# A change to a kernel

A Trainium2 kernel in raw Bass. Each change is traced through the code before it is run; then its result is given, and at the end why.

## The inputs

From the reference program:

~~~python
kernel_name = 'mk_xattn_seq_d4_seqx_r4_5b8101'
~~~

The reference program's inputs, by name, type and shape:

~~~text
x: float32 [32, 128, 256]
ctx_1024: float32 [32, 128, 256]
mask_SxS2_ik0: int32 [128, 128]
mask_Bx1x1xS2_if1: int32 [32, 1, 1, 128]
L0_xattn_Wq1: float32 [16, 256, 16]
L0_xattn_Wk1: float32 [16, 256, 16]
L0_xattn_Wv1: float32 [16, 256, 16]
L0_xattn_Wq2: float32 [16, 256, 16]
L0_xattn_Wk2: float32 [16, 256, 16]
L0_xattn_Wv2: float32 [16, 256, 16]
L0_xattn_ln1_g: float32 [256]
L0_xattn_ln1_b: float32 [256]
L0_xattn_ln2_g: float32 [256]
L0_xattn_ln2_b: float32 [256]
L0_xattn_ln3_g: float32 [256]
L0_xattn_ln3_b: float32 [256]
L0_xattn_fc1_w: float32 [256, 256]
L0_xattn_fc1_b: float32 [256]
L0_xattn_fc2_w: float32 [256, 256]
L0_xattn_fc2_b: float32 [256]
L1_xattn_self_wq: float32 [256, 256]
L1_xattn_self_bq: float32 [256]
L1_xattn_self_wk: float32 [256, 256]
L1_xattn_self_bk: float32 [256]
L1_xattn_self_wv: float32 [256, 256]
L1_xattn_self_bv: float32 [256]
L1_xattn_self_wo: float32 [256, 256]
L1_xattn_self_bo: float32 [256]
L1_xattn_cross_wq: float32 [256, 256]
L1_xattn_cross_bq: float32 [256]
L1_xattn_cross_wk: float32 [256, 256]
L1_xattn_cross_bk: float32 [256]
L1_xattn_cross_wv: float32 [256, 256]
L1_xattn_cross_bv: float32 [256]
L1_xattn_cross_wo: float32 [256, 256]
L1_xattn_cross_bo: float32 [256]
L1_xattn_ff_w1: float32 [256, 1024]
L1_xattn_ff_b1: float32 [1024]
L1_xattn_ff_w2: float32 [1024, 256]
L1_xattn_ff_b2: float32 [256]
L1_xattn_n1_g: float32 [256]
L1_xattn_n1_b: float32 [256]
L1_xattn_n2_g: float32 [256]
L1_xattn_n2_b: float32 [256]
L1_xattn_n3_g: float32 [256]
L1_xattn_n3_b: float32 [256]
L2_xattn_Wq: float32 [256, 1024]
L2_xattn_bq: float32 [1024]
L2_xattn_Wk: float32 [256, 1024]
L2_xattn_bk: float32 [1024]
L2_xattn_Wv: float32 [256, 1024]
L2_xattn_bv: float32 [1024]
L2_xattn_Wo: float32 [1024, 256]
L2_xattn_bo: float32 [256]
L2_xattn_gamma: float32 [256]
L2_xattn_beta: float32 [256]
L3_xattn_W_qkv: float32 [768, 256]
L3_xattn_b_qkv: float32 [768]
L3_xattn_W_o: float32 [256, 256]
L3_xattn_b_o: float32 [256]
L3_xattn_ln_gamma: float32 [256]
L3_xattn_ln_beta: float32 [256]
~~~

## The kernel

This version passes the check below. Parts that the changes do not touch are left out, as marked.

~~~python
from contextlib import ExitStack
import numpy as np
import concourse.bass as bass
from concourse import mybir
ALU = mybir.AluOpType
ACT = mybir.ActivationFunctionType
AX_X = mybir.AxisListType.X
F32 = mybir.dt.float32
F32R = mybir.dt.float32r
BF16 = mybir.dt.bfloat16
I32 = mybir.dt.int32
P = 128
BATCH, SEQ, D, HEADS = 32, 128, 256, 16
KC = D // P
DK, DK2 = 16, 64
FF0, FF1 = 256, 1024
STREAMS = 4
ROUNDS = BATCH // STREAMS
ATTS = 6
HU = HEADS // 2
UNITS = ATTS * STREAMS * 2
BIG = 2.0 ** 100
EPS = 1e-5
WIDE = 4
MASKED_BY_LENGTH = (0, 1)
WEIGHTS = [("q0", D), ("k0", D), ("v0", D), ("q1", D), ("k1", D), ("v1", D), ("f0", FF0), ("g0", D),
           ("q2", D), ("k2", D), ("v2", D), ("o2", D), ("q3", D), ("k3", D), ("v3", D), ("o3", D),
           ("f1", FF1), ("g1", D), ("q4", HEADS * DK2), ("k4", HEADS * DK2), ("v4", HEADS * DK2), ("o4", D),
           ("q5", D), ("k5", D), ("v5", D), ("o5", D)]
W_ROWS = {"g1": FF1, "o4": HEADS * DK2}
COLUMN_BIASES = [("f0", FF0), ("q2", D), ("k2", D), ("q3", D), ("k3", D), ("f1", FF1),
                 ("q4", HEADS * DK2), ("k4", HEADS * DK2), ("v4", HEADS * DK2), ("q5", D), ("k5", D)]
ROWS = [("ln0g", D), ("ln0b", D), ("ln1g", D), ("ln1b", D), ("lnfg", D), ("lnfb", D), ("g0", D),
        ("v2", D), ("o2", D), ("ln2g", D), ("ln2b", D), ("v3", D), ("o3", D), ("ln3g", D), ("ln3b", D),
        ("g1", D), ("lnhg", D), ("lnhb", D), ("o4", D), ("ln4g", D), ("ln4b", D),
        ("v5", D), ("o5", D), ("ln5g", D), ("ln5b", D)]
ROWS_EARLY = 7
def offsets(parts, width=lambda n: n):
    at, out = 0, {}
    for name, n in parts:
        out[name] = at
        at += width(n)
    return out, at
W_AT, W_COLS = {}, 0
for _name, _n in WEIGHTS:
    W_AT[_name] = W_COLS
    W_COLS += W_ROWS.get(_name, D) // P * _n
CB_AT, CB_COLS = offsets(COLUMN_BIASES, lambda n: n // P)
ROW_AT, ROW_COLS = offsets(ROWS)
CONSTS = [("ident", P), ("causal", P), ("khead", 4), ("qhead", HU), ("iota", P)]
C_AT, C_COLS = offsets(CONSTS)
LN_OF = {("att", 0): "ln0", ("att", 1): "ln1", ("ff", 1): "lnf", ("att", 2): "ln2", ("att", 3): "ln3",
         ("ff", 3): "lnh", ("att", 4): "ln4", ("att", 5): "ln5"}
XT_AFTER = [None, ("att", 0), ("att", 1), ("ff", 1), ("att", 2), ("att", 3), ("ff", 3), ("att", 4)]
XT_FOR_ATT = [0, 1, 3, 4, 6, 7]
def make_order():
    extra = {}
    def put(step, slot, *item):
        extra.setdefault((step, slot), []).append(item)
    plan = {
        -1: [(4, 0, "XT", 0), (4, 0, "CT"), (5, 0, "K"), (5, 1, "Q"), (6, 1, "L", 0), (7, 1, "L", 1), (7, 0, "V")],
        0: [(3, 0, "E1"), (4, 0, "XT", 1), (4, 0, "CM"), (5, 0, "K"), (5, 1, "Q"), (6, 1, "L", 0), (7, 1, "L", 1),
            (7, 0, "V")],
        1: [(3, 0, "E1"), (4, 0, "XT", 2), (4, 2, "F1", 0), (5, 0, "F2"), (6, 0, "XT", 3), (6, 1, "K"), (6, 2, "Q"),
            (7, 0, "V")],
        2: [(3, 0, "E1"), (3, 1, "E2"), (3, 2, "E3"), (5, 0, "K"), (5, 1, "XT", 4), (6, 0, "Q"), (7, 0, "V")],
        3: [(3, 0, "E1"), (3, 1, "E2"), (3, 2, "E3"), (4, 1, "XT", 5), (4, 2, "F1", 0), (4, 2, "F1", 1), (5, 1, "F2"),
            (5, 2, "K", 0), (6, 0, "K", 1), (6, 1, "XT", 6), (6, 2, "Q", 0), (6, 2, "Q", 1), (7, 0, "V", 0),
            (7, 1, "V", 1)],
        4: [(3, 0, "E3"), (5, 0, "K"), (5, 1, "XT", 7), (6, 0, "Q"), (7, 0, "V")],
        5: [(3, 0, "E1"), (3, 1, "E2"), (3, 2, "E3")],
    }
    for s in range(STREAMS):
        for a, pieces in plan.items():
            for step, slot, kind, *c in pieces:
                b = a + (kind in ("K", "Q", "V", "L"))
                put(8 * a + 2 * s + step, slot, kind, *((s,) if kind in ("CT", "CM") else (c[0], s) if kind == "XT"
                    else (b, s, c[0] if c else 0)))
    out = []
    for n in range(-4, UNITS + 4):
        live = lambda m: 0 <= m < UNITS
        out.append(("STEP", n))
        out += [("T", n - 1, 0), ("T", n - 1, 1)] * live(n - 1)
        out += extra.pop((n, 0), [])
        out += [("A", n)] * live(n)
        out += [("S", n + 1)] * live(n + 1)
        out += [("PV", n - 1, 0)] * live(n - 1)
        out += extra.pop((n, 1), [])
        out += [("PV", n - 1, 1)] * live(n - 1)
        out += extra.pop((n, 2), [])
    assert not extra, extra
    return out
ORDER = make_order()
def is_norm(it):
    return it[0] == "E1" and it[1] in (0, 1) or it[0] in ("E3", "F2")
def make_dve_pool_order():
    def in_turn(rest):
        norms = [it for it, _ in rest if is_norm(it)]
        others = [r for r in rest if not is_norm(r[0])]
        first = [(norms[0], "rest"), *others, (norms[0], "end")] if norms else others
        return first + [(it, part) for it in norms[1:] for part in ("rest", "end")]
    out, rest = [], []
    for it in ORDER:
        kind = it[0]
        if kind == "STEP":
            out, rest = out + in_turn(rest), []
        elif kind == "S":
            out, rest = out + [(it, "first")] + in_turn(rest), []
        elif kind == "A":
            rest.append((it, "rest"))
        else:
            out.append((it, "first"))
            rest.append((it, "rest"))
    return out + in_turn(rest)
DVE_POOL_ORDER = make_dve_pool_order()
BY_ACT = {"T", "XT", "CT", "CM", "Q", "E2", "F1"}
BY_DVE = {"K", "V", "L", "E1", "E3", "F2"}
def unit(n):
    return n // (2 * STREAMS), n // 2 % STREAMS, n % 2
def norms():
    out = []
    for it in ORDER:
        if is_norm(it):
            out.append(("ff" if it[0] == "F2" else "att", it[1], it[2]))
    return out
def xb_pieces():
    after = {("ff", 1): "o2", ("att", 2): "o3", ("ff", 3): "o4", ("att", 4): "o5", ("att", 1): "g0", ("att", 3): "g1"}
    return [(after[n[:2]], n[2]) for n in norms() if n[:2] in after], after
INDEX = {
    "tile": [it for it in ORDER if it[0] in BY_ACT | BY_DVE],
    "tile_act": [it for it in ORDER if it[0] in BY_ACT],
    "tile_dve": [it for it in ORDER if it[0] in BY_DVE],
    "unit": [it[1] for it in ORDER if it[0] == "S"],
    "half": [it[1:] for it in ORDER if it[0] == "PV"],
    "ctx": [it[1] for it in ORDER if it[0] == "PV" and it[2] == 1 and (it[1] % 2 == 1 or unit(it[1])[0] == WIDE)],
    "e1": [it[1:] for it in ORDER if it[0] == "E1"],
    "residual": [it[1:3] for it in ORDER if it[0] == "E1" and it[1] in (0, 1)],
    "norm": norms(),
    "xb": xb_pieces()[0],
    "length": [it[1:] for it in ORDER if it[0] == "L"],
    "k_narrow": [it[1:3] for it in ORDER if it[0] == "K" and it[1] != WIDE],
    "q_narrow": [it[1:3] for it in ORDER if it[0] == "Q" and it[1] != WIDE],
    "q0": [it[1:3] for it in ORDER if it[0] == "Q" and it[1] in MASKED_BY_LENGTH],
    "stream": list(range(STREAMS)),
    "wide": [n for n in range(UNITS) if unit(n)[0] == WIDE],
}
COUNT = {k: len(v) for k, v in INDEX.items()}
AT = {k: {key: i for i, key in enumerate(v)} for k, v in INDEX.items()}
XB_AFTER = xb_pieces()[1]
def build(nc, x, ctx_in, mask_ss, mask_bs, weights, col_bias, row_vec, consts, out):
    with ExitStack() as stack:
        def sb(name, shape, dt=F32):
            return stack.enter_context(nc.sbuf_tensor(name, shape, dt))
        def sem(name):
            return stack.enter_context(nc.semaphore(name))
        W = sb("W", [P, W_COLS])
        RV = sb("RV", [P, ROW_COLS])
        CB = sb("CB", [P, CB_COLS])
        ident = sb("ident", [P, P])
        half = sb("half", [P, 1])
        ident_b = sb("ident_b", [P, P], BF16)
        causal_b = sb("causal_b", [P, P], BF16)
        khead = sb("khead", [P, 4])
        qhead = sb("qhead", [P, HU])
        iota = sb("iota", [HU, P])
        ones_b = sb("ones_b", [64, P], BF16)
        mask_ss_b = sb("mask_ss_b", [P, P], BF16)
        per_stream = lambda name, shape, dt=F32: [sb(f"{name}{s}", shape, dt) for s in range(STREAMS)]
        per_pair = lambda name, shape, dt=F32: [sb(f"{name}{i}", shape, dt) for i in range(2)]
        x_in, c_in = per_stream("x_in", [P, D]), per_stream("c_in", [P, D])
        X, XB = per_stream("X", [P, D]), per_stream("XB", [P, D])
        XT, CT = per_stream("XT", [P, D]), per_stream("CT", [P, D])
        seen0, seen1 = per_stream("seen0_", [P, 1]), per_stream("seen1_", [P, 1])
        mask_rows_i, mask_rows_b = per_pair("mask_bs_i", [64, P], I32), per_pair("mask_bs_b", [64, P], BF16)
        mask_row = [slice(32 * (s % 2), 32 * (s % 2) + 1) for s in range(STREAMS)]
        mask_bs_i = [mask_rows_i[s // 2][mask_row[s], :] for s in range(STREAMS)]
        mask_bs_b = [mask_rows_b[s // 2][mask_row[s], :] for s in range(STREAMS)]
        def wide_and_parts(name, cols, parts):
            offset = nc.sbuf_base
            return sb(name, [P, cols]), [nc.alloc_sbuf_tensor_at(part, [P, n], F32R, offset=offset + 4 * at)[:, :]
                                         for part, at, n in parts]
        QT, KT, Qall, Qhigh, Qlow, Kspread = [], [], [], [], [], []
        for i in range(2):
            q, parts = wide_and_parts(f"QT{i}", 8 * P, [(f"Qhigh{i}_0", 0, D), (f"Qhigh{i}_1", D, D), (f"Qlow{i}", 2 * D, D)])
            QT, Qall, Qhigh, Qlow = QT + [q], Qall + [q[:, 3 * D:4 * D]], Qhigh + [parts[0:2]], Qlow + [parts[2]]
            k, parts = wide_and_parts(f"KT{i}", 2 * 8 * P, [(f"Kspread{i}_{u}", u * 8 * P, 8 * P) for u in range(2)])
            KT, Kspread = KT + [k], Kspread + [parts]
        Kall, Kparts = sb("Kall", [P, D]), [sb(f"Kparts{u}", [P, D]) for u in range(2)]
        V16, V64 = per_pair("V16_", [P, HEADS, 32]), per_pair("V64_", [P, HEADS * DK2])
        OT, O, OnT = per_pair("OT", [P, 8 * P]), per_pair("O", [P, D]), per_pair("OnT", [P, D])
        KTp, CmT = [v[:, 0:D] for v in V64], [v[:, D:2 * D] for v in V64]
        LB = [v[0:HU, 2 * D:2 * D + HU * P // 2].bitcast(BF16) for v in V64]
        q0 = per_pair("q0_", [P, 2, HU])
        rsum = per_pair("rsum", [P, HEADS])
        Pr = per_pair("Pr", [P, HU * P])
        PT = per_pair("PT", [P, 4 * P])
        nmax = per_pair("nmax", [P, HU])
        wsum, wrec = per_pair("wsum", [P, HU]), per_pair("wrec", [P, HU])
        stats, mv, rstd, xc = sb("stats", [P, 6]), sb("mv", [P, 2]), per_pair("rstd", [P, 1]), sb("xc", [P, D])
        ne, cnt, crec, lval, lrow = (per_pair("ne", [HU, P]), sb("cnt", [HU, 1]), sb("crec", [HU, 1]), sb("lval", [HU, 1]),
                                     sb("lrow", [HU, P], BF16))
        absmax = sb("absmax", [P, 1])
        ps = lambda name, n: stack.enter_context(nc.psum_tensor(name, [P, n], F32))
        SC = [ps("SC0", 1024), ps("SC1", 1024)]
        OTp = ps("OTp", 512)
        M = [ps(f"M{i}", 512) for i in range(3)]
        w_in = {name: sem(f"w_{name}") for name, _ in WEIGHTS}
        rows_in, rows_late_in, cols_in, consts_in, masks_in = (sem("rows_in"), sem("rows_late_in"), sem("cols_in"),
                                                               sem("consts_in"), sem("masks_in"))
        m_loaded, mask_done = [sem(f"m_loaded{s}") for s in range(STREAMS)], sem("mask_done")
        x_loaded, c_loaded, stored = ([sem(f"x_loaded{s}") for s in range(STREAMS)],
                                      [sem(f"c_loaded{s}") for s in range(STREAMS)],
                                      [sem(f"stored{s}") for s in range(STREAMS)])
        ready_dve, ready_act = sem("ready_dve"), sem("ready_act")
        cols_scaled = sem("cols_scaled")
        scores = sem("scores")
        context = sem("context")
        tile_full = sem("tile_full")
        tile_act = sem("tile_act")
        tile_dve = sem("tile_dve")
        probs = sem("probs")
        context_out = sem("context_out")
        maxima = sem("maxima")
        q_high, q_low, q_twice = sem("q_high"), sem("q_low"), sem("q_twice")
        k_high, k_low, k_spread = sem("k_high"), sem("k_low"), sem("k_spread")
        q0_done = sem("q0_done")
        len_cnt, len_rec, len_val, len_row, len_mask = (sem("len_cnt"), sem("len_rec"),
                                                                sem("len_val"), sem("len_row"), sem("len_mask"))
        recip_done, recip_masked = sem("recip_done"), sem("recip_masked")
        summed, stats_done, var_done, eps_done, centred, normed = (
            sem("summed"), sem("stats_done"), sem("var_done"), sem("eps_done"), sem("centred"), sem("normed"))
        rstd_done, xb_half, xb_done = sem("rstd_done"), sem("xb_half"), sem("xb_done")
        abs0, seen0_done, abs1, seen1_done, cm_done = (sem("abs0"), sem("seen0_done"), sem("abs1"), sem("seen1_done"),
                                                       sem("cm_done"))
        wide_sum, wide_rec, wide_norm = sem("wide_sum"), sem("wide_rec"), sem("wide_norm")
        def weight(name, k, a, b):
            n = dict(WEIGHTS)[name]
            return W[:, W_AT[name] + k * n + a:W_AT[name] + k * n + b]
        def row(name, n=D, at=0):
            return RV[:, ROW_AT[name] + at:ROW_AT[name] + at + n]
        from_one = (tile_act, probs, context_out, tile_dve, k_low, k_spread, len_mask)
        def waiter(eng, r):
            def wait(s, kind, key):
                eng.wait_ge(s, r * COUNT[kind] + (AT[kind][key] + 1 + (s in from_one)))
            def wait_nth(s, kind, i):
                assert s in from_one
                eng.wait_ge(s, r * COUNT[kind] + (max(i + 1, 0) + 1))
            return wait, wait_nth
        def tile_of(it):
            return M[AT["tile"][it] % len(M)]
        def width(a):
            return DK2 if a == WIDE else DK
        block = stack.enter_context(nc.Block())
        @block.sync
        def _(sp):
            def load(r, s):
                sp.dma_start(x_in[s][:, :], x[r * STREAMS + s, :, :]).then_inc(x_loaded[s], 16)
                sp.dma_start(c_in[s][:, :], ctx_in[r * STREAMS + s, :, :]).then_inc(c_loaded[s], 16)
                sp.dma_start(mask_bs_i[s], mask_bs[bass.ds(r * STREAMS + s, 1), :]).then_inc(m_loaded[s], 16)
            def load_weight(name):
                rows, n = W_ROWS.get(name, D), dict(WEIGHTS)[name]
                dst = W[:, W_AT[name]:W_AT[name] + rows // P * n].rearrange("p (k n) -> p k n", n=n)
                sp.dma_start(dst, weights[name].rearrange("(k p) n -> p k n", p=P)).then_inc(w_in[name], 16)
            for s in range(STREAMS):
                sp.sem_inc(stored[s], 16)
            sp.dma_start(Pr[0][:, 0:C_COLS], consts[:, :]).then_inc(consts_in, 16)
            load(0, 0)
            for name in ("k0", "q0", "v0"):
                load_weight(name)
            for s in range(1, STREAMS):
                load(0, s)
            early = ROW_AT[ROWS[ROWS_EARLY][0]]
            sp.dma_start(RV[:, 0:early], row_vec[0:1, 0:early].to_broadcast([P, early])).then_inc(rows_in, 16)
            sp.dma_start(CB[:, :], col_bias[:, :]).then_inc(cols_in, 16)
            sp.dma_start(PT[0][:, 0:P].bitcast(I32), mask_ss[:, :]).then_inc(masks_in, 16)
            for name, _n in WEIGHTS[3:8]:
                load_weight(name)
            sp.dma_start(RV[:, early:ROW_COLS],
                         row_vec[0:1, early:ROW_COLS].to_broadcast([P, ROW_COLS - early])).then_inc(rows_late_in, 16)
            for name, _n in WEIGHTS[8:]:
                load_weight(name)
            def store(r, s):
                value = sp.to_reg(r * COUNT["norm"] + (AT["norm"][("att", 5, s)] + 1))
                sp.wait_ge(consts_in, 16)
                sp.wait_ge(normed, value)
                sp.dma_start(out[r * STREAMS + s, :, :], X[s][:, :]).then_inc(stored[s], 16)
            with sp.Fori(1, ROUNDS) as r:
                for s in range(STREAMS):
                    value = sp.to_reg((r - 1) * STREAMS + (s + 1))
                    sp.wait_ge(consts_in, 16)
                    sp.wait_ge(cm_done, value)
                    load(r, s)
                for s in range(STREAMS):
                    store(r - 1, s)
            for s in range(STREAMS):
                store(ROUNDS - 1, s)
            for s in range(STREAMS):
                sp.wait_ge(stored[s], 16 * ROUNDS + 16)
        @block.tensor
        def _(pe):
            pe.wait_ge(ready_act, 1)
            pe.wait_ge(ready_dve, 1)
            with pe.Fori(0, ROUNDS) as r:
                wait, wait_nth = waiter(pe, r)
                def free_tile(it):
                    i = AT["tile"][it]
                    if i >= len(M):
                        old = INDEX["tile"][i - len(M)]
                        if old[0] in BY_ACT:
                            wait(tile_act, "tile_act", old)
                        else:
                            wait(tile_dve, "tile_dve", old)
                    else:
                        wait_nth(tile_act, "tile_act", -1)
                        wait_nth(tile_dve, "tile_dve", -1)
                def product(dst, lhsTs, rhss):
                    for k, (a, b) in enumerate(zip(lhsTs, rhss)):
                        last = pe.matmul(dst, a, b, start=(k == 0), stop=(k == len(lhsTs) - 1))
                    return last
                def turn(dst, src, n):
                    for i in range(n):
                        last = pe.transpose(dst[:, i * P:(i + 1) * P], src[:, i * P:(i + 1) * P], ident[:, :])
                    return last
                def by_weight(it, name, src, tiles, first=0):
                    pe.wait_ge(w_in[name], 16)
                    for j in range(tiles):
                        m = (first + j) * P
                        last = product(tile_of(it)[:, j * P:(j + 1) * P],
                                       [weight(name, k, m, m + P) for k in range(KC)],
                                       [src[:, k * P:(k + 1) * P] for k in range(KC)])
                    last.then_inc(tile_full, 1)
                def by_tokens(it, name, src, n, at=0, chunks=KC):
                    pe.wait_ge(w_in[name], 16)
                    product(tile_of(it)[:, 0:n], [src[:, k * P:(k + 1) * P] for k in range(chunks)],
                            [weight(name, k, at, at + n) for k in range(chunks)]).then_inc(tile_full, 1)
                for it in ORDER:
                    kind = it[0]
                    if kind in BY_ACT | BY_DVE:
                        free_tile(it)
                    if kind == "XT":
                        j, s = it[1:]
                        if j == 0:
# ... lines 343 to 348 left out
                    elif kind == "CT":
                        s = it[1]
                        pe.wait_ge(c_loaded[s], r * 16 + 16)
                        turn(tile_of(it), c_in[s], KC).then_inc(tile_full, 1)
                    elif kind == "CM":
                        s = it[1]
                        wait(cm_done, "stream", s)
                        turn(tile_of(it), O[s % 2], KC).then_inc(tile_full, 1)
                    elif kind in ("K", "V"):
                        _, a, s, c = it
                        if a in (0, 2):
                            wait(tile_act, "tile_act", ("XT", XT_FOR_ATT[a], s))
                            src = XT[s]
                        elif a == 1:
                            wait(tile_act, "tile_act", ("CM", s))
                            src = CmT[s % 2]
                        else:
# ... lines 366 to 371 left out
                    elif kind == "Q":
                        _, a, s, c = it
                        wait(tile_act, "tile_act", ("XT", XT_FOR_ATT[a], s))
                        by_weight(it, f"q{a}", XT[s], 4 if a == WIDE else 2, 4 * c)
                    elif kind == "L":
                        _, a, s, c = it
                        wait(q0_done, "q0", (a, s))
                        wait(tile_dve, "tile_dve", ("K", a, s, 0))
                        pe.matmul(tile_of(it)[0:HU, 0:P], q0[s % 2][:, c, :], KTp[s % 2][:, c * P:(c + 1) * P],
                                  start=True, stop=True).then_inc(tile_full, 1)
                    elif kind == "S":
                        n = it[1]
# ... lines 384 to 386 left out
                        if a == WIDE:
                            wait(tile_act, "tile_act", ("Q", a, s, c))
                            wait(tile_dve, "tile_dve", ("K", a, s, c))
                            for j in range(HU):
                                rows, cols = 64 * (j % 2), (4 * c + j // 2) * P
                                at = (4 * (j % 2) + j // 2) * P
                                last = pe.matmul(sc[:, at:at + P], q[rows:rows + 64, cols:cols + P],
                                                 k[rows:rows + 64, cols:cols + P], start=True, stop=True,
                                                 skip_group_check=True)
                            last.then_inc(scores, 1)
                            continue
# ... lines 398 to 402 left out
                        for u in range(2):
# ... lines 404 to 408 left out
                            if a == 0:
                                terms.append((ident_b[:, :], heads(causal_b[:, :])))
                            if a in MASKED_BY_LENGTH:
                                terms.append((ones_b[0:HU, :], LB[c][:, u * 512:(u + 1) * 512]))
                            if a == 2:
                                terms.append((ident_b[:, :], heads(mask_ss_b[:, :])))
                            if a == 3:
                                wait(mask_done, "stream", s)
                                terms.append((ones_b[mask_row[s], :], heads(mask_bs_b[s])))
                            last = product(sc[:, u * 512:(u + 1) * 512], *zip(*terms))
                        last.then_inc(scores, 1)
# ... lines 420 to 426 left out
                    elif kind == "PV":
                        _, n, u = it
                        a, s, c = unit(n)
                        wait(tile_act, "tile_act", ("T", n, u))
                        if c == 0 and u == 0 or a == WIDE:
                            if n == 0:
                                wait_nth(context_out, "ctx", -1)
                            else:
                                before = [m for m in INDEX["ctx"] if m < n][-1]
                                wait(context_out, "ctx", before)
                        if n % 2 == 0 and u == 0 or a == WIDE:
                            wait(tile_dve, "tile_dve", ("V", a, s, c if a == WIDE else 0))
                        for e in range(4):
                            rhs = PT[u][:, e * P:(e + 1) * P]
                            if a == WIDE:
                                h = HU * c + 2 * e + u
                                last = pe.matmul(OTp[64 * u:64 * u + 64, e * P:(e + 1) * P],
                                                 V64[s % 2][:, h * DK2:(h + 1) * DK2],
                                                 rhs, start=True, stop=True, skip_group_check=True)
                            else:
                                h = HU * c + 4 * u + e
                                cols = (2 * c + u) * P
                                last = pe.matmul(OTp[32 * e:32 * e + 32, cols:cols + P], V16[s % 2][:, h, :], rhs,
                                                 start=True, stop=True, skip_group_check=True)
                        last.then_inc(context, 1)
                    elif kind == "E1":
                        _, a, s, _c = it
                        wait(context_out, "ctx", 8 * a + 2 * s + 1)
                        turn(tile_of(it), OT[s % 2], 4).then_inc(tile_full, 1)
                    elif kind == "E2":
                        _, a, s, _c = it
                        wait(tile_dve, "tile_dve", ("E1", a, s, 0))
                        turn(tile_of(it), O[s % 2], KC).then_inc(tile_full, 1)
                    elif kind == "E3":
# ... lines 461 to 467 left out
                    elif kind == "F1":
                        _, a, s, c = it
                        wait(tile_act, "tile_act", ("XT", 2 if a == 1 else 5, s))
                        if a == 1:
                            by_weight(it, "f0", XT[s], FF0 // P)
                        else:
                            by_weight(it, "f1", XT[s], 4, 4 * c)
                    elif kind == "F2":
                        _, a, s, _c = it
# ... lines 477 to 479 left out
        def _(act):
# ... lines 481 to 490 left out
            with act.Fori(0, ROUNDS) as r:
                wait, wait_nth = waiter(act, r)
                for it in ORDER:
                    kind = it[0]
                    if kind in BY_ACT:
                        wait(tile_full, "tile", it)
                    if kind == "XT":
                        s = it[2]
                        act.activation(XT[s][:, :], tile_of(it)[:, 0:D], ACT.Copy).then_inc(tile_act, 1)
                    elif kind == "CT":
                        act.activation(CT[it[1]][:, :], tile_of(it)[:, 0:D], ACT.Copy).then_inc(tile_act, 1)
                    elif kind == "CM":
                        act.activation(CmT[it[1] % 2], tile_of(it)[:, 0:D], ACT.Copy).then_inc(tile_act, 1)
                    elif kind == "E2":
# ... lines 505 to 549 left out
                    elif kind == "T":
                        act.activation(PT[it[2]][:, :], tile_of(it)[:, :], ACT.Copy).then_inc(tile_act, 1)
                    elif kind == "PV" and it[2] == 1 and it[1] in AT["ctx"]:
                        n = it[1]
                        a, s, c = unit(n)
# ... lines 555 to 564 left out
        def _(dve):
# ... lines 566 to 586 left out
            with dve.Fori(0, ROUNDS) as r:
# ... lines 588 to 601 left out
                def norm_end(what, a, s):
                    key, i = (what, a, s), AT["norm"][(what, a, s)] % 2
                    name = LN_OF[(what, a)]
                    wait(centred, "norm", key)
                    wait(rstd_done, "norm", key)
                    if (what, a) == ("att", 0):
                        dve.wait_ge(stored[s], r * 16 + 16)
                    dve.scalar_tensor_tensor(out=X[s][:, :], in0=xc[:, :], scalar=rstd[i][:, 0:1],
                                             in1=row(name + "b"), op0=ALU.mult, op1=ALU.add).then_inc(normed, 1)
                def e1_rest(it):
                    _, a, s, _c = it
                    wait(tile_dve, "tile_dve", it)
                    dve.tensor_tensor(O[s % 2][:, :], O[s % 2][:, :], (x_in if a == 0 else X)[s][:, :],
                                      ALU.add).then_inc(summed, 1)
                    wait(summed, "residual", (a, s))
                    norm("att", a, s)
                def mask_context(s):
                    wait(normed, "norm", ("att", 0, s))
                    dve.tensor_reduce(absmax[:, :], X[s][:, :], AX_X, ALU.max,
                                      apply_absolute_value=True).then_inc(abs1, 1)
                    wait(abs1, "stream", s)
                    dve.tensor_scalar(seen1[s][:, :], absmax[:, :], 0.0, None, ALU.is_gt).then_inc(seen1_done, 1)
                    wait(seen1_done, "stream", s)
                    dve.wait_ge(c_loaded[s], r * 16 + 16)
                    dve.tensor_scalar(O[s % 2][:, :], c_in[s][:, :], seen1[s][:, 0:1], None,
                                      ALU.mult).then_inc(cm_done, 1)
                for it, part in DVE_POOL_ORDER:
                    kind = it[0]
                    if kind in BY_DVE and part == "first":
                        wait(tile_full, "tile", it)
                    if part == "end":
                        norm_end("ff" if kind == "F2" else "att", it[1], it[2])
                        if kind == "E1" and it[1] == 0:
                            mask_context(it[2])
                        continue
                    if kind == "XT" and it[1] == 0 and part == "rest":
                        s = it[2]
                        dve.wait_ge(x_loaded[s], r * 16 + 16)
                        dve.tensor_reduce(absmax[:, :], x_in[s][:, :], AX_X, ALU.max,
                                          apply_absolute_value=True).then_inc(abs0, 1)
                        wait(abs0, "stream", s)
                        dve.tensor_scalar(seen0[s][:, :], absmax[:, :], 0.0, None, ALU.is_gt).then_inc(seen0_done, 1)
                        dve.wait_ge(m_loaded[s], r * 16 + 16)
                        dve.tensor_scalar(mask_bs_b[s], mask_bs_i[s], 0.0, -BIG, ALU.is_equal,
                                          ALU.mult).then_inc(mask_done, 1)
                    elif kind == "K" and it[1] == WIDE and part == "first":
                        _, a, s, c = it
                        t = tile_of(it)
# ... lines 650 to 653 left out
                        last.then_inc(tile_dve, 1)
                    elif kind == "K" and it[1] != WIDE:
                        _, a, s, c = it
                        t = tile_of(it)
                        k = KTp[s % 2] if a in (0, 1) else Kall[:, :]
                        if part == "first":
                            if a in (0, 1):
                                last = dve.tensor_copy(k, t[:, 0:D])
# ... lines 662 to 679 left out
                        last.then_inc(k_low, 1)
                    elif kind == "Q" and it[1] in MASKED_BY_LENGTH and part == "first":
                        _, a, s, c = it
                        wait(tile_act, "tile_act", it)
                        first = Qall[s % 2].rearrange("p (c t) -> p c t", t=P)[:, :, 0:1]
                        dve.tensor_tensor(q0[s % 2][:, :, :], first.to_broadcast([P, 2, HU]),
                                          qhead[:, :].unsqueeze(1).to_broadcast([P, 2, HU]),
                                          ALU.mult).then_inc(q0_done, 1)
                    elif kind == "Q" and it[1] != WIDE and part == "rest":
                        _, a, s, c = it
                        wait(q_high, "q_narrow", (a, s))
# ... lines 691 to 694 left out
                        last.then_inc(q_low, 1)
                    elif kind == "V" and part == "first":
                        _, a, s, c = it
                        if a == WIDE:
                            last = dve.tensor_copy(V64[s % 2][:, 512 * c:512 * (c + 1)], tile_of(it)[:, :])
                        else:
# ... lines 701 to 704 left out
                            else:
                                if a == 2 and s == 0:
                                    dve.wait_ge(rows_late_in, 16)
                                last = dve.tensor_tensor(dst, src, row(f"v{a}").rearrange("p (h d) -> p h d", d=DK),
                                                         ALU.add)
                        last.then_inc(tile_dve, 1)
                    elif kind == "L":
                        _, a, s, c = it
                        key = (a, s, c)
                        if part == "first":
                            dve.tensor_scalar(ne[c][:, :], tile_of(it)[0:HU, 0:P], 0.0, None,
                                              ALU.not_equal).then_inc(tile_dve, 1)
# ... lines 717 to 727 left out
                    elif kind == "S":
# ... lines 729 to 731 left out
                        dve.tensor_reduce(nmax[i][:, :], SC[i][:, :].rearrange("p (h t) -> p h t", t=P), AX_X, ALU.max,
                                          negate=True).then_inc(maxima, 1)
                    elif kind == "A" and unit(it[1])[0] == WIDE:
                        n = it[1]
                        i = n % 2
# ... lines 737 to 740 left out
                        dve.reciprocal(wrec[i][:, :], wsum[i][:, :]).then_inc(wide_rec, 1)
                    elif kind == "E1":
                        _, a, s, _c = it
                        t = tile_of(it)[:, :].rearrange("p (h d) -> p h d", d=32)
                        rec = rsum[s % 2]
                        key = (a, s, 0)
                        if part == "rest":
                            if a in (0, 1):
                                e1_rest(it)
# ... lines 750 to 763 left out
                    elif kind == "E3":
                        _, a, s, _c = it
                        if part == "rest":
                            wait(tile_dve, "tile_dve", it)
                            norm("att", a, s)
# ... lines 769 to 771 left out
                    elif kind == "F2":
                        _, a, s, _c = it
                        if part == "rest":
                            wait(tile_dve, "tile_dve", it)
                            norm("ff", a, s)
# ... lines 777 to 785 left out
        def _(pool):
# ... lines 787 to 790 left out
            with pool.Fori(0, ROUNDS) as r:
                wait, wait_nth = waiter(pool, r)
                def invert_deviation(what, a, s):
                    key = (what, a, s)
                    i = AT["norm"][key] % 2
                    wait(eps_done, "norm", key)
                    pool.tensor_tensor(rstd[i][:, :], rstd[i][:, :], half[:, :], ALU.pow).then_inc(rstd_done, 1)
                def add_bias(what, a, s):
                    key = (what, a, s)
                    if (what, a) not in XB_AFTER:
                        return
                    name = XB_AFTER[(what, a)]
                    wait(normed, "norm", key)
# ... lines 804 to 808 left out
                    else:
                        if name == "o2" and s == 0:
                            pool.wait_ge(rows_late_in, 16)
                        pool.tensor_tensor(XB[s][:, :], X[s][:, :], row(name), ALU.add).then_inc(xb_done, 1)
                for it, part in DVE_POOL_ORDER:
                    kind = it[0]
                    if part == "first":
                        continue
                    if kind == "A" and unit(it[1])[0] == WIDE:
                        n = it[1]
                        i = n % 2
                        wait(wide_rec, "wide", n)
                        p = Pr[i][:, :].rearrange("p (h t) -> p h t", t=P)
                        pool.tensor_tensor(p, p, wrec[i][:, :].unsqueeze(2).to_broadcast([P, HU, P]),
                                           ALU.mult).then_inc(wide_norm, 1)
                    elif kind == "K" and it[1] != WIDE:
                        _, a, s, c = it
                        wait(k_low, "k_narrow", (a, s))
# ... lines 827 to 832 left out
                    elif kind == "L":
                        _, a, s, c = it
                        wait(len_row, "length", (a, s, c))
                        pool.tensor_tensor(LB[c].rearrange("p (h t) -> p h t", t=P),
                                           ident[0:HU, 0:HU].unsqueeze(2).to_broadcast([HU, HU, P]),
                                           lrow[:, :].unsqueeze(1).to_broadcast([HU, HU, P]), ALU.mult).then_inc(len_mask, 1)
                    elif is_norm(it):
                        what = "ff" if kind == "F2" else "att"
                        (invert_deviation if part == "rest" else add_bias)(what, it[1], it[2])
def shape_constants():
    c = np.zeros((P, C_COLS), np.float32)
    p = np.arange(P)[:, None]
    t = np.arange(P)[None, :]
    c[:, C_AT["ident"]:][:, :P] = p == t
    c[:, C_AT["causal"]:][:, :P] = np.where(t > p, -BIG, 0.0)
    c[:, C_AT["khead"]:][:, :4] = p % 64 // DK == np.arange(4)[None, :]
    c[:, C_AT["qhead"]:][:, :HU] = p // DK == np.arange(HU)[None, :]
    c[:, C_AT["iota"]:][:, :P] = t
    return c
def kernel(**inputs):
    import concourse.bacc as bacc
# ... lines 854 to 889 left out
    ap = {k: nc.dram_tensor(k, a.shape, mybir.dt.from_np(a.dtype), kind="ExternalInput").ap() for k, a in arrays.items()}
    out = nc.dram_tensor("out", (BATCH, SEQ, D), F32, kind="ExternalOutput").ap()
    build(nc, ap["x"], ap["ctx_in"], ap["mask_ss"], ap["mask_bs"], {name: ap[f"w_{name}"] for name, _ in WEIGHTS},
          ap["col_bias"], ap["row_vec"], ap["consts"], out)
    r = run(nc, [arrays], core_ids=[0])
    return r.results[0]["out"]
~~~

## The check

Each version is built for the chip and then run in the instruction-level simulator with its race detector on. The run must end, and the outputs must be finite and agree with the reference within bounds. A version can fail by a data race, a semaphore race, a deadlock, NaN or inf, wrong values, a read of memory that it has not written, or a refusal by the build. The simulator fills memory that was never written with NaN and refuses most reads of bytes that still belong to an earlier tile.

## Change 1, to the kernel above

~~~diff
--- before.py
+++ after.py
@@ -59,7 +59,7 @@
         extra.setdefault((step, slot), []).append(item)
     plan = {
         -1: [(4, 0, "XT", 0), (4, 0, "CT"), (5, 0, "K"), (5, 1, "Q"), (6, 1, "L", 0), (7, 1, "L", 1), (7, 0, "V")],
-        0: [(3, 0, "E1"), (4, 0, "XT", 1), (4, 0, "CM"), (5, 0, "K"), (5, 1, "Q"), (6, 1, "L", 0), (7, 1, "L", 1),
+        0: [(3, 0, "E1"), (4, 1, "XT", 1), (4, 1, "CM"), (5, 0, "K"), (5, 1, "Q"), (6, 1, "L", 0), (7, 1, "L", 1),
             (7, 0, "V")],
         1: [(3, 0, "E1"), (4, 0, "XT", 2), (4, 2, "F1", 0), (5, 0, "F2"), (6, 0, "XT", 3), (6, 1, "K"), (6, 2, "Q"),
             (7, 0, "V")],
@@ -94,24 +94,25 @@
 def is_norm(it):
     return it[0] == "E1" and it[1] in (0, 1) or it[0] in ("E3", "F2")
 def make_dve_pool_order():
-    def in_turn(rest):
-        norms = [it for it, _ in rest if is_norm(it)]
-        others = [r for r in rest if not is_norm(r[0])]
-        first = [(norms[0], "rest"), *others, (norms[0], "end")] if norms else others
-        return first + [(it, part) for it in norms[1:] for part in ("rest", "end")]
-    out, rest = [], []
+    out, later = [], []
+    before_scores = True
     for it in ORDER:
         kind = it[0]
         if kind == "STEP":
-            out, rest = out + in_turn(rest), []
+            out, later, before_scores = out + later, [], True
         elif kind == "S":
-            out, rest = out + [(it, "first")] + in_turn(rest), []
-        elif kind == "A":
-            rest.append((it, "rest"))
+            out, later, before_scores = out + [(it, "first")] + later, [], False
+        elif kind in ("K", "Q", "A") and before_scores:
+            out.append((it, "first"))
+            later.append((it, "rest"))
+        elif is_norm(it):
+            ends = [item for item in later if item[1] == "end"]
+            later = [item for item in later if item[1] != "end"]
+            out += ends + [(it, "first"), (it, "rest")]
+            later.insert(0, (it, "end"))
         else:
-            out.append((it, "first"))
-            rest.append((it, "rest"))
-    return out + in_turn(rest)
+            out += [(it, "first"), (it, "rest")]
+    return out + later
 DVE_POOL_ORDER = make_dve_pool_order()
 BY_ACT = {"T", "XT", "CT", "CM", "Q", "E2", "F1"}
 BY_DVE = {"K", "V", "L", "E1", "E3", "F2"}
~~~

### Trace

1. Hunk 1, plan row 0: `XT 1` and `CM` move from slot 0 to slot 1 of step 2s+4. This touches tile numbering over `M[0..2]`, `tile_full`, `tile_act`, `cm_done`, `XT`, and `CmT` (inside `V64`). Hunk 2, `make_dve_pool_order`:
 - `in_turn` goes.
 - K, Q and A before the scores emit "first" now and "rest" after S.
 - A norm emits "first" and "rest" at once, with its "end" deferred.
 - Everything else emits both parts at once.
 - A formerly emitted only "rest".
 - No shape or buffer size changes.

2. New positions for stream 0. E1(0,0) is in step 3, slot 0. Step 4 runs T, A(4), S(5), PV(3,0), XT(1,0), CM(0), L(0,3,0), PV(3,1). K(1,0) is in step 5, slot 0. Streams 1 to 3 have E1 at steps 5, 7, 9 and CM at steps 6, 8, 10, in slot 1. K(1,s) follows at 7, 9, 11, so `wait(tile_act, "tile_act", ("CM", s))` still names an earlier item of PE's order.

3. Do tile numbers and release counts go stale? `INDEX["tile"]`, `"tile_act"` and `"tile_dve"` are all built from `ORDER`, and `free_tile` looks up the item three places back in the same list. They follow the move.

4. Can PE block at CM(0)? It needs `cm_done` from DVE's `mask_context(0)`, which runs at E1(0,0)'s "end". In step 3 E1's "first" and "rest" come at once, then S(4) "first", then the "end". PE issued S(4) in step 3, before step 4's CM. DVE's end also needs `rstd_done`; Pool meets E1's "rest" before its "end" in the same list. No cycle shows.

5. Are `O` and `CmT` reused too early? E1(0,2) writes `O[0]` in step 7, after waiting for its `tile_full`, which PE raises after the CM(0) transpose. V(1,0) reads `CmT[0]` in step 7, slot 0, and CM(2) is in step 8. PE's E1 and CM increments lie on the right side of those reads. The Trainium skill's TensorE page says matmuls complete in program order, so a later transpose's increment covers the earlier one.

6. Can two norms share `xc`, `stats` and `mv` at once? The branch does `out += ends + [(it, "first"), (it, "rest")]`, so a pending "end" is issued before the next norm's "rest". At the last step `return out + later` flushes the remainder. The body of `norm` is partly left out, but its relative order against `norm_end` is kept.

7. Do the extra "first"/"rest" pairs run anything twice on DVE? Each branch in turn:
 - XT: `it[1] == 0 and part == "rest"`, once.
 - wide K: `part == "first"`, once.
 - narrow K: split by part, with the remainder left out.
 - Q: both branches test part.
 - V: `part == "first"`.
 - L: tests part.
 - E1, E3 and F2: begin with `if part == "rest"`.
 - S: has no test, but the maker emits only "first" for it.
 - T, PV, CT, CM: no branch printed.
 
 That leaves A.

8. A on DVE is `elif kind == "A" and unit(it[1])[0] == WIDE:`. The condition has no part test. A always precedes S in its step, so `before_scores` is true and the list holds `("A", n)` "first", S(n+1) "first", then `("A", n)` "rest". Before, `rest.append((it, "rest"))` gave one visit. For `WIDE = 4` the units are 32 to 63 restricted to unit(n)[0] == 4, that is n = 32 to 39, and 8 of them. Now 8 units make 16 visits per round.

9. Counts: `COUNT["wide"]` is 8, and the visible tail `dve.reciprocal(wrec[i][:, :], wsum[i][:, :]).then_inc(wide_rec, 1)` stands at the branch's own indentation. Unit 32 first visit: `wide_rec` = 1; second visit: 2. Unit 33: 3, 4. Unit 39 ends at 16 where 8 is expected. Pool skips "first" (`if part == "first": continue`), so it visits each unit once. Its wait for unit 33 in round 0 is `wide_rec >= 2`, already met by unit 32's second visit.

10. Lines 737 to 740, which produce `wsum` and could hold a guard, are left out. The old list never gave A a "first", so the passing code needed none, and the reciprocal sits unconditionally at branch level in the printed part. An early `continue` there cannot be excluded from the page, so this leaves a small doubt.

11. Consequence at unit 32 in round 0, i = 0. The first visit raises `wide_rec` to 1. Pool passes `wait(wide_rec, "wide", n)` when it reaches A's "rest" and multiplies `Pr[0]` in place by `wrec[0]`. DVE, after S(33) "first", enters the branch again and rewrites `wrec[0]` with `reciprocal`. Pool may be reading `wrec[0]` at that moment. Pool's only wait is for value 1, and no printed DVE wait looks at `wide_norm` there. That is a read on Pool and a write on DVE of one buffer with nothing ordering them.

12. Unit 33, i = 1: Pool's wait for 2 is met before any write of `wrec[1]` for this unit. It can thus normalise `Pr[1]` with unwritten or old `wrec[1]`, while ACT may still be writing `Pr[1]`. A read of memory that it has not written, or wrong values, could follow, but the unordered accesses on `wrec[0]` come sooner. The increments of `wide_rec` all come from one engine in sequence, so a semaphore race is a weaker reading.

13. No hang follows from extra increments, since every wait is `wait_ge` and the counts only run ahead. Earlier attentions (0 to 3) never enter the A branch, so failure would be met at unit 32.

14. Ranking: the doubled A visit, unordered on `wrec[0]` between DVE and Pool, is met first under the race detector. Stale reciprocals at unit 33 come after. The slot move of XT and CM appears sound. The forecast is a data race, held back only by the unseen four lines.

Verdict before the run: it fails with a data race (chance of passing: 10 in 100).

### Result

The version failed with a data race.

~~~text
RaceCondition: Single-core race (core 0)
WRITE(wsum0) without proper synchronization with prior op READ(wsum0) which is DVE instruction #459, but this WRITE is only synchronized with DVE instructions through #458.
Prior Instruction I-7259 : DVE Reciprocal wait:S[wide_sum]>=R[DVE_tmp_6029] out=[dt.float32@wrec0_set:[[8, 128], [1, 8]]] in=[dt.float32@wsum0_set:[[8, 128], [1, 8]]]  update:S[wide_rec]++1
Current Instruction I-7263 : DVE TensorReduce wait:S[probs]>=R[DVE_tmp_7254] out=[dt.float32@wsum0_set:[[8, 128], [1, 8]]] in=[dt.float32@Pr0_set:[[1024, 128], [128, 8], [1, 128]]] op=AluOpType.add axis=AxisListType.X  update:S[wide_sum]++1
~~~

## Trying a fix

Step 8 found this fault: "A" now gets a "first" and a "rest". The message shows it on wsum0: DVE's TensorReduce I-7263 rewrites what Reciprocal I-7259, DVE instruction #459, read, with synchronisation only through #458. The repair must restore one visit per unit.

~~~diff
--- before.py
+++ after.py
@@ -103,5 +103,7 @@
         elif kind == "S":
             out, later, before_scores = out + [(it, "first")] + later, [], False
-        elif kind in ("K", "Q", "A") and before_scores:
+        elif kind == "A":
+            later.append((it, "rest"))
+        elif kind in ("K", "Q") and before_scores:
             out.append((it, "first"))
             later.append((it, "rest"))
~~~

Each wide unit gets one DVE visit, after the next scores' maxima, so wide_rec rises 8 times per round, as COUNT["wide"] expects, and Pool's single visit matches. The reworked norm placement and the later XT and CM stay. Round 0 got as far as the wide units without an earlier report. What remains is an ordering fault in attentions 4 and 5 or at a round boundary, likely small because both engines walk the same list. Chance of passing: 85 in 100.

The patched version passed the check.

The pass confirms that one visit per wide unit clears the reported pair, and that the moved `XT` and `CM` and the new norm placement hold in the check; the patched version was not run on a chip. For the pair itself the patch cures the fault for the check. It also stops the doubled `wide_rec` count. It adds no wait and gives up only the extra "first" of A. No run tested the two hunks apart.

## Why change 1 failed

The rule comes from the message: a write must be ordered after an earlier read of the same bytes, on one engine too. The second visit to a unit waits on `probs` for a count that the first visit had likely met already, so that wait orders nothing after the reciprocal between them.

Before the change, `rest.append((it, "rest"))` gave one visit. The next write of the same `wsum` belonged to a later unit, whose `probs` wait likely follows this unit's `wide_rec` through Pool and the score chain; those lines are partly left out.

On a chip. This kernel was not run on a chip.

The trace in hindsight. Step 8 decided it: A is visited twice on DVE. The pair was misnamed. Step 11 chose Pool's read of `wrec[0]` against DVE's rewrite, but the report is about `wsum0`, with both accesses on DVE.

Three statements are false. Step 1 has "Everything else emits both parts at once", but S emits only "first", as step 7 says. Step 8 has "the units are 32 to 63", while `UNITS` is 48, so units end at 47; its 32 to 39, 8 units and 16 visits hold. Step 14 has "is met first under the race detector", but the second visit's reduction into `wsum[0]` precedes its reciprocal into `wrec[0]`.

Step 10 rested on left-out lines; the message shows that they hold no guard against the second visit. The early `wide_rec` of steps 9 and 12 was not run to a report; the patched version, with one visit, lacks it.

To carry over, for the check. When a rewritten order list gives an item an additional part, check each engine's branch for a test of that part, and recount its increments. For a body run twice, look at the first write of the second run against the last read of the first.
